# Two six-layer windowed-attention stacks around a linear-attention block

A Trainium2 kernel in Tile, and a series of changes to it. Each change is traced through the code, then its result is given.

`ffn_module` runs six layers of windowed attention with a gated feed-forward, twice, and `linear_module` runs a linear-attention block between the two runs. In each layer the tokens go in eight chunks of 256, and each chunk's stages are entered in `plan` by step and position, four steps to a chunk. The plan is sorted and emitted inside `with tc.manual_schedule():`, so later chunks are projected while earlier ones are in their softmax, and `feed_forward` advances one `yield` at a time on blocks of 512 tokens. TensorE writes eight PSUM banks shared by `ps_sim`, `ps_small` and `ps_ss`; VectorE and ScalarE evacuate them and, with GpSimd, combine the results in the `work` pool, and SP moves data between partitions. Semaphores are generated from the accesses, and a slot is given again only after all accessors of its earlier tile.

## The inputs

The reference program's inputs, by name, type and shape:

~~~text
L0_attn_x: float32 [1, 2048, 128]
L0_attn_norm1_g: float32 [128]
L0_attn_norm1_b: float32 [128]
L0_attn_qkv_w: float32 [384, 128]
L0_attn_proj_w: float32 [128, 128]
L0_attn_proj_b: float32 [128]
L0_attn_norm2_g: float32 [128]
L0_attn_norm2_b: float32 [128]
L0_attn_fc1_w: float32 [512, 128]
L0_attn_fc1_b: float32 [512]
L0_attn_fc2_w: float32 [128, 512]
L0_attn_fc2_b: float32 [128]
L0_ffn_Wqkv: float32 [6, 128, 3072]
L0_ffn_q_scale: float32 [6, 64]
L0_ffn_k_scale: float32 [6, 64]
L0_ffn_Wo: float32 [6, 1024, 128]
L0_ffn_ln_g: float32 [6, 128]
L0_ffn_ln_b: float32 [6, 128]
L0_ffn_W1: float32 [6, 128, 682]
L0_ffn_b1: float32 [6, 682]
L0_ffn_W2: float32 [6, 341, 128]
L0_ffn_b2: float32 [6, 128]
~~~

## The kernel

This version passes the check below.

~~~python
from contextlib import ExitStack
import concourse.bass as bass
import concourse.tile as tile
from concourse import mybir
from concourse._compat import with_exitstack
F32 = mybir.dt.float32
BF16 = mybir.dt.bfloat16
AF = mybir.ActivationFunctionType
ALU = mybir.AluOpType
AX = mybir.AxisListType
PSUM = bass.MemoryType.PSUM
P = 128
N = 2048
DEPTH = 6
HEADS = 16
DH = 64
INNER = HEADS * DH
WIN = 32
CH = 512
NCH = N // CH
AC = 256
NAC = N // AC
SQ = 64
SK = SQ + WIN
STEPS = 4
DI = 341
LASTI = DI - 2 * P
HID = 512
LN_EPS = 1e-5
@with_exitstack
def kernel_body(ctx: ExitStack, tc: tile.TileContext, a: dict, out: bass.AP):
    nc = tc.nc
    const = ctx.enter_context(tc.tile_pool(name="const", bufs=1))
    xo = const.tile([P, N], F32, name="xo")
    for c in range(NCH):
        nc.sync.dma_start(xo[:, c * CH : (c + 1) * CH], a["xT"][:, c * CH : (c + 1) * CH])
    rot = const.tile([P, 2, 3, AC], F32, name="rot")
    nc.sync.dma_start(rot.rearrange("p s r t -> p (s r t)"), a["rot"])
    qks = const.tile([P, DEPTH, 2, 2], F32, name="qks")
    nc.sync.dma_start(qks.rearrange("p l s h -> p (l s h)"), a["qks"])
    band = const.tile([P, 2, SK], BF16, name="band")
    nc.sync.dma_start(band, a["band"])
    ident_b = const.tile([P, P], BF16, name="ident_b")
    nc.sync.dma_start(ident_b, a["ident_b"])
    sq_consts = const.tile([P, 4, P], F32, name="sq_consts")
    nc.sync.dma_start(sq_consts, a["squares"])
    ident, hmask, sel_r, rot_m = (sq_consts[:, i, :] for i in range(4))
    sel = const.tile([P, 5, 32], F32, name="sel")
    nc.sync.dma_start(sel, a["sel"])
    lvec = const.tile([P, DEPTH, 9], F32, name="lvec")
    nc.sync.dma_start(lvec, a["lvec"])
    avec = const.tile([P, 10], F32, name="avec")
    nc.sync.dma_start(avec, a["avec"])
    mean_w = const.tile([P, P], F32, name="mean_w")
    nc.vector.memset(mean_w, 1.0 / P)
    eps_ln = const.tile([P, 1], F32, name="eps_ln")
    nc.vector.memset(eps_ln, LN_EPS)
    xa = const.tile([P, N + 1], F32, name="xa")
    xf = const.tile([P, N + 1], F32, name="xf")
    for t in (xa, xf):
        nc.gpsimd.memset(t[:, 0:1], 0.0)
    rnk = [const.tile([P, 2, P], F32, name=f"rnk{i}") for i in range(2)]
    for t in rnk:
        nc.gpsimd.memset(t, 0.0)
    def halves(t0, n):
        return ((slice(0, 64), slice(t0, t0 + n)), (slice(64, P), slice(t0 + 1, t0 + n + 1)))
    def mean_var(pool, ps, src, xc, nm):
        mean_ps = ps(f"mean_{nm}")
        nc.tensor.matmul(mean_ps, mean_w, src, start=True, stop=True)
        nc.vector.tensor_tensor(xc, src, mean_ps, ALU.subtract)
        sq = pool.tile([P, CH], F32, tag="lnsq", name=f"lnsq_{nm}", bufs=1)
        nc.scalar.activation(sq, xc, AF.Square)
        return sq
    def variances(sq, var):
        for j in range(4):
            nc.tensor.matmul(
                var[:, j : j + 1], sq[:, j * P : (j + 1) * P], mean_w[:, 0:1],
                start=True, stop=True,
            )
    def broadcast(ps, rstd, nm):
        rb = ps(f"rb_{nm}")
        for j in range(4):
            nc.tensor.matmul(
                rb[:, j * P : (j + 1) * P],
                rstd[:, j : j + 1].to_broadcast([P, P]),
                ident,
                start=True,
                stop=True,
            )
        return rb
    def layernorm(pool, ps, src, name, put):
        xc = pool.tile([P, N], F32, tag="xc", name=f"xc_{name}", bufs=1)
        var_ps = ps(f"var_{name}")
        for c in range(NCH):
            sq = mean_var(pool, ps, src(c), xc[:, c * CH : (c + 1) * CH], f"{name}_{c}")
            variances(sq, var_ps[:, 4 * c : 4 * c + 4])
        rstd = pool.tile([P, 4 * NCH], F32, tag="rstd", name=f"rstd_{name}", bufs=2)
        nc.scalar.activation(rstd, var_ps[:, 0 : 4 * NCH], AF.Sqrt, bias=eps_ln)
        nc.vector.reciprocal(rstd, rstd)
        for c in range(NCH):
            rb = broadcast(ps, rstd[:, 4 * c : 4 * c + 4], f"{name}_{c}")
            put(c, xc[:, c * CH : (c + 1) * CH], rb)
    def ffn_module(m, last):
        with ExitStack() as st:
            wp = st.enter_context(tc.tile_pool(name=f"w{m}", bufs=1))
            def load_qk(l, g):
                w = wp.tile([P, 4, P], F32, tag=f"wqk{g}", name=f"wqk{g}_{m}_{l}")
                nc.sync.dma_start(w, a["Wqk"][l].rearrange("p (g f) -> p g f", g=4)[:, g, :]
                                  .rearrange("p (u f) -> p u f", u=4))
                return w
            def load_v(l, j):
                w = wp.tile([P, CH], F32, tag=f"wv{j}", name=f"wv{j}_{m}_{l}")
                nc.sync.dma_start(w, a["Wv"][l, :, j * CH : (j + 1) * CH])
                return w
            def load_o(l):
                w = wp.tile([P, 8, P], F32, tag="wo", name=f"wo_{m}_{l}")
                nc.sync.dma_start(w, a["Wo"][l].rearrange("(c p) f -> p c f", p=P))
                return w
            def load_ffn(l):
                w1 = wp.tile([P, 2, DI], F32, tag="w1", name=f"w1_{m}_{l}")
                w2 = wp.tile([P, 3, P], F32, tag="w2", name=f"w2_{m}_{l}")
                nc.sync.dma_start(w1, a["W1"][l].rearrange("p (s f) -> p s f", s=2))
                nc.sync.dma_start(
                    w2[:, 0:2, :], a["W2"][l, 0 : 2 * P, :].rearrange("(c p) f -> p c f", p=P)
                )
                nc.sync.dma_start(w2[0:LASTI, 2, :], a["W2"][l, 2 * P : DI, :])
                return w1, w2
            wqk = [load_qk(0, g) for g in range(4)]
            wv = [load_v(0, j) for j in range(2)]
            wo = load_o(0)
            wf = load_ffn(0)
            with ExitStack() as ln:
                lp = ln.enter_context(tc.tile_pool(name=f"ln{m}", bufs=2))
                lps = ln.enter_context(tc.tile_pool(name=f"lps{m}", bufs=4, space=PSUM))
                def put(c, xc, rb):
                    for rows, cols in halves(c * CH, CH):
                        nc.vector.tensor_tensor(xa[rows, cols], xc[rows], rb[rows], ALU.mult)
                layernorm(
                    lp,
                    lambda nm: lps.tile([P, CH], F32, tag="s", name=nm),
                    lambda c: xo[:, c * CH : (c + 1) * CH],
                    f"o{m}",
                    put,
                )
            work = st.enter_context(tc.tile_pool(name=f"work{m}", bufs=2))
            ps_sim = st.enter_context(tc.tile_pool(name=f"ps_sim{m}", bufs=3, space=PSUM))
            ps_small = st.enter_context(tc.tile_pool(name=f"ps_small{m}", bufs=4, space=PSUM))
            ps_ss = st.enter_context(tc.tile_pool(name=f"ps_ss{m}", bufs=1, space=PSUM))
            def small(name):
                return ps_small.tile([P, CH], F32, tag="small", name=name)
            tabs = {}
            def tables(l, s):
                t = work.tile([P, 4, AC], F32, tag="tab", name=f"tab{s}_{m}_{l}", bufs=3)
                for i, (r, half) in enumerate(((0, 0), (1, 0), (2, 1), (0, 1))):
                    nc.gpsimd.tensor_scalar(
                        t[:, i, :], rot[:, s, r, :], qks[:, l, s, half : half + 1], None, ALU.mult
                    )
                tabs[l, s] = t
            chunks = {}
            def chunk(l, c):
                if (l, c) not in chunks:
                    chunks[l, c] = {"nm": f"{m}_{l}_{c}"}
                return chunks[l, c]
            def project(l, c, g, s):
                d = chunk(l, c)
                nm = f"{d['nm']}_{g}"
                if g == 0 and s == 0:
                    d["q"] = work.tile([P, 2, 4, AC], F32, tag="abq", name=f"abq_{nm}", bufs=1)
                if g % 2 == 0 and s == 1:
                    d["k", g // 2] = work.tile(
                        [P, 2, 2, AC], F32, tag="abk", name=f"abk_{nm}", bufs=3
                    )
                xs = xa[:, c * AC : (c + 1) * AC]
                ps = small(f"p{s}_{nm}")
                ps3 = ps.rearrange("p (u t) -> p u t", u=2)
                for u in range(2):
                    nc.tensor.matmul(
                        ps3[:, u, :], wqk[g][:, 2 * s + u, :], xs, start=True, stop=True
                    )
                prod = work.tile([P, 2, 2, AC], F32, tag="prod", name=f"prod{s}_{nm}", bufs=2)
                nc.vector.tensor_tensor(
                    prod,
                    ps3.unsqueeze(2).to_broadcast([P, 2, 2, AC]),
                    tabs[l, s].rearrange("p (u v) t -> p u v t", u=2),
                    ALU.mult,
                )
                sq = work.tile([P, 2, AC], F32, tag="sq", name=f"sq{s}_{nm}", bufs=4)
                nc.scalar.activation(sq, ps3, AF.Square)
                d["sq", g, s] = sq
                to = d["q"][:, :, g, :] if s == 0 else d["k", g // 2][:, :, g % 2, :]
                nc.gpsimd.tensor_tensor(to, prod[:, 0], prod[:, 1], ALU.add)
                if c == NAC - 1 and s == 1 and l + 1 < DEPTH:
                    wqk[g] = load_qk(l + 1, g)
            def square_sums(l, c, g):
                d = chunk(l, c)
                if g == 0:
                    d["ss"] = ps_ss.tile([P, CH], F32, tag="ss", name=f"ss_{d['nm']}")
                for u in range(4):
                    nc.tensor.matmul(
                        d["ss"][32 * u : 32 * u + 32, 0:AC],
                        sel[:, g, :],
                        d["sq", g, u // 2][:, u % 2, :],
                        start=(g == 0), stop=(g == 3),
                    )
            def values_proj(l, c, i):
                d = chunk(l, c)
                t, j = divmod(i, 2)
                ti = 2 * c + t
                nm = f"{d['nm']}_{i}"
                if j == 0:
                    d["v", t] = work.tile([P, INNER], F32, tag="v", name=f"v_{nm}", bufs=2)
                v = d["v", t]
                ps = small(f"pv_{nm}")
                nc.tensor.matmul(ps, xa[:, ti * P : (ti + 1) * P], wv[j], start=True, stop=True)
                nc.scalar.copy(v[:, j * CH : (j + 1) * CH], ps)
                if c == NAC - 1 and t == 1 and l + 1 < DEPTH:
                    wv[j] = load_v(l + 1, j)
            def values_windows(l, c, t):
                d = chunk(l, c)
                ti = 2 * c + t
                nm = f"{d['nm']}_{t}"
                v = d["v", t]
                ve = work.tile([SK, INNER], F32, tag="ve", name=f"ve_{nm}", bufs=2)
                vo = work.tile([SK, INNER], F32, tag="vo", name=f"vo_{nm}", bufs=2)
                if ti == 0:
                    nc.gpsimd.memset(ve[0:WIN, :], 0.0)
                else:
                    vp = d["v", 0] if t else chunks[l, c - 1]["v", 1]
                    nc.sync.dma_start(ve[0:WIN, :], vp[96:P, :])
                nc.sync.dma_start(ve[WIN:SK, :], v[0:64, :])
                nc.sync.dma_start(vo, v[WIN:P, :])
                d["vs", t] = (ve, vo)
            def gather_q(l, c):
                d = chunk(l, c)
                h = work.tile([P, 8, AC], F32, tag="hq", name=f"hq_{d['nm']}")
                d["hq"] = h
                for j in range(4):
                    for u in range(2):
                        r = 64 * (j % 2) + 32 * u
                        nc.sync.dma_start(
                            h[r : r + 32, j // 2 :: 2, :], d["q"][32 * j : 32 * j + 32, u]
                        )
            def gather_k(l, c, g2):
                d = chunk(l, c)
                if g2 == 0:
                    d["hk"] = work.tile([P, 8, WIN + AC], F32, tag="hk", name=f"hk_{d['nm']}")
                for j in range(4):
                    for u in range(2):
                        r = 64 * (j % 2) + 32 * u
                        first = 4 * g2 + j // 2
                        nc.sync.dma_start(
                            d["hk"][r : r + 32, first : first + 3 : 2, WIN:],
                            d["k", g2][32 * j : 32 * j + 32, u],
                        )
            def norms_a(l, c):
                d = chunk(l, c)
                nm = d["nm"]
                ss = work.tile([P, AC], F32, tag="ss", name=f"sss_{nm}", bufs=1)
                nc.vector.tensor_copy(ss, d["ss"][:, 0:AC])
                d["sss"] = ss
            def norms_b(l, c):
                d = chunk(l, c)
                nm, ss = d["nm"], d["sss"]
                nt = small(f"nt_{nm}")
                for t in range(2):
                    nc.tensor.matmul(
                        nt[:, 32 * t : 32 * t + 32], ss[:, t * P : (t + 1) * P], sel[:, 4, :],
                        start=True, stop=True,
                    )
                n = work.tile([P, 2, 2, HEADS], F32, tag="n", name=f"n_{nm}", bufs=1)
                nc.vector.tensor_scalar(
                    n.rearrange("p t s h -> p (t s h)"), nt[:, 0:64], 1e-24, None, ALU.max
                )
                d["n"] = n
            def norms_c(l, c):
                d = chunk(l, c)
                nm, n = d["nm"], d["n"]
                nc.scalar.activation(n, n, AF.Sqrt)
                rq = work.tile([P, 2, HEADS], F32, tag="rq", name=f"rq_{nm}", bufs=2)
                nc.vector.reciprocal(rq, n[:, :, 0, :])
                d["rq"] = rq
                rk = rnk[c % 2]
                nc.vector.reciprocal(
                    rk.rearrange("p t (g r) -> p t g r", g=4)[:, :, :, 0:4],
                    n[:, :, 1, :].rearrange("p t (g j) -> p t g j", g=4),
                )
            def spread_norms(l, c):
                d = chunk(l, c)
                nm = d["nm"]
                rt = small(f"rt_{nm}")
                for t in range(2):
                    nc.tensor.transpose(rt[:, t * P : (t + 1) * P], rnk[c % 2][:, t, :], ident)
                rts = work.tile([P, AC], F32, tag="rts", name=f"rts_{nm}", bufs=1)
                nc.vector.tensor_copy(rts, rt[:, 0:AC])
                d["rts"] = rts
            def scale_keys(l, c, g2):
                d = chunk(l, c)
                nm, rts = d["nm"], d["rts"]
                rs = [small(f"r_{nm}_{2 * g2 + i}") for i in range(2)]
                for i in range(2):
                    rows = slice(32 * (2 * g2 + i), 32 * (2 * g2 + i) + 32)
                    nc.tensor.matmul(
                        rs[i][:, 0:AC], sel_r[rows, :], rts[rows, :], start=True, stop=True
                    )
                for i in range(2):
                    k = d["k", g2][:, :, i, :]
                    nc.vector.tensor_tensor(
                        k, k, rs[i][:, 0:AC].unsqueeze(1).to_broadcast([P, 2, AC]), ALU.mult
                    )
                gather_k(l, c, g2)
            def earlier_keys(l, c):
                d = chunk(l, c)
                first = d["hk"][:, :, 0:WIN]
                if c == 0:
                    nc.gpsimd.memset(first, 0.0)
                    return
                ps = small(f"pk_{d['nm']}")
                ps3 = ps[:, 0 : 8 * WIN].rearrange("p (h t) -> p h t", h=8)
                nc.tensor.matmul(
                    ps3, rot_m, chunks[l, c - 1]["hk"][:, :, AC:], start=True, stop=True
                )
                nc.scalar.copy(first, ps3)
            def similarities(l, c, step):
                d = chunk(l, c)
                t, h8 = divmod(step, 2)
                nm = f"{d['nm']}_{step}"
                mask = band[:, 0 if 2 * c + t == 0 else 1, :].unsqueeze(1).to_broadcast([P, 4, SK])
                sims = [ps_sim.tile([P, CH], F32, tag="sim", name=f"sim_{nm}_{p}") for p in range(2)]
                sims = [s[:, 0 : 4 * SK].rearrange("p (i k) -> p i k", k=SK) for s in sims]
                for par in range(2):
                    nc.tensor.matmul(
                        sims[par], ident_b, mask, start=True, stop=False, skip_group_check=True
                    )
                for i in range(4):
                    for s in range(2):
                        for par in range(2):
                            rows = slice(64 * par, 64 * par + 64)
                            at = t * P + SQ * s
                            nc.tensor.matmul(
                                sims[par][SQ * s : SQ * s + SQ, i, :],
                                d["hq"][rows, 4 * h8 + i, at : at + SQ],
                                d["hk"][rows, 4 * h8 + i, at : at + SK],
                                start=False, stop=True, skip_group_check=True,
                            )
                d["sims", step] = sims
                st8 = work.tile([P, 2, 2, 4], F32, tag="st8", name=f"st8_{nm}", bufs=3)
                d["st8", step] = st8
                rq = d["rq"][:, t, 8 * h8 : 8 * h8 + 8].rearrange("p (i r) -> p r i", r=2)
                for par in range(2):
                    nc.vector.tensor_reduce(
                        st8[:, 0, par, :], sims[par], AX.X, ALU.max, negate=True
                    )
                    nc.vector.tensor_tensor(
                        st8[:, 0, par, :], st8[:, 0, par, :], rq[:, par, :], ALU.mult
                    )
            def exponentials(l, c, step, par):
                d = chunk(l, c)
                t, h8 = divmod(step, 2)
                if par == 0:
                    d["e", step] = work.tile(
                        [P, 2, 4, SK], F32, tag="e", name=f"e_{d['nm']}_{step}", bufs=3
                    )
                e, st8 = d["e", step], d["st8", step]
                rq = d["rq"][:, t, 8 * h8 : 8 * h8 + 8].rearrange("p (i r) -> p r i", r=2)
                for i in range(4):
                    nc.scalar.activation(
                        e[:, par, i, :], d["sims", step][par][:, i, :], AF.Exp,
                        bias=st8[:, 0, par, i : i + 1],
                        scale=rq[:, par, i : i + 1],
                        accum_out=st8[:, 1, par, i : i + 1],
                    )
            def normalised(l, c, step):
                d = chunk(l, c)
                st8 = d["st8", step]
                nc.vector.reciprocal(st8[:, 1], st8[:, 1])
                ef = d["e", step].rearrange("p r i k -> p (r i) k")
                nc.gpsimd.tensor_tensor(
                    ef, ef,
                    st8[:, 1].rearrange("p r i -> p (r i)").unsqueeze(2).to_broadcast([P, 8, SK]),
                    ALU.mult,
                )
            def transposed(l, c, step, par):
                d = chunk(l, c)
                nm = f"{d['nm']}_{step}"
                if par == 0:
                    d["eT", step] = work.tile([SK, 8, P], F32, tag="eT", name=f"eT_{nm}")
                te = small(f"te_{nm}_{par}")
                te3 = te.rearrange("p (i q) -> p i q", q=P)
                for i in range(4):
                    nc.tensor.transpose(te3[0:SK, i, :], d["e", step][:, par, i, :], ident)
                nc.vector.tensor_copy(d["eT", step][:, 4 * par : 4 * par + 4, :], te3[0:SK])
            def values(l, c, step):
                d = chunk(l, c)
                t, h8 = divmod(step, 2)
                nm = f"{d['nm']}_{step}"
                if h8 == 0:
                    d["oT", t] = work.tile([P, 8, P], F32, tag="oT", name=f"oT_{nm}", bufs=3)
                av = small(f"av_{nm}")
                av3 = av.rearrange("p (i q) -> p i q", q=P)
                for i in range(4):
                    for s in range(2):
                        for par in range(2):
                            h = 8 * h8 + 2 * i + par
                            nc.tensor.matmul(
                                av3[64 * par : 64 * par + 64, i, SQ * s : SQ * s + SQ],
                                d["vs", t][s][:, h * DH : (h + 1) * DH],
                                d["eT", step][:, 4 * par + i, SQ * s : SQ * s + SQ],
                                start=True, stop=True,
                            )
                nc.scalar.copy(d["oT", t][:, 4 * h8 : 4 * h8 + 4, :], av3)
            def output(l, c, t):
                nonlocal wo
                d = chunk(l, c)
                y = small(f"y_{d['nm']}_{t}")
                for i in range(8):
                    nc.tensor.matmul(
                        y[:, 0:P], wo[:, i, :], d["oT", t][:, i, :], start=(i == 0), stop=(i == 7)
                    )
                for rows, cols in halves(c * AC + t * P, P):
                    nc.vector.tensor_tensor(xf[rows, cols], y[rows, 0:P], xa[rows, cols], ALU.add)
                if t == 1 and c == NAC - 1 and l + 1 < DEPTH:
                    wo = load_o(l + 1)
            def feed_forward(l, f):
                nonlocal wf
                nm = f"{m}_{l}_{f}"
                t0 = f * CH
                xc = work.tile([P, CH], F32, tag="xc", name=f"xc_{nm}", bufs=1)
                sq = mean_var(work, small, xf[:, t0 : t0 + CH], xc, nm)
                yield
                var = small(f"var_{nm}")
                variances(sq, var)
                yield
                rstd = work.tile([P, 4], F32, tag="rstd", name=f"rstd_{nm}", bufs=2)
                nc.scalar.activation(rstd, var[:, 0:4], AF.Sqrt, bias=eps_ln)
                nc.vector.reciprocal(rstd, rstd)
                yield
                rb = broadcast(small, rstd, nm)
                nc.vector.tensor_tensor(xc, xc, rb, ALU.mult)
                nc.gpsimd.tensor_scalar(
                    xc, xc, lvec[:, l, 0:1], lvec[:, l, 1:2], ALU.mult, ALU.add
                )
                yield
                w1, w2 = wf
                h = work.tile([P, 3, CH], F32, tag="h", name=f"h_{nm}", bufs=1)
                for j in range(3):
                    r = P if j < 2 else LASTI
                    ps = [small(f"pf_{nm}_{j}_{s}") for s in range(2)]
                    for s in (1, 0):
                        nc.tensor.matmul(
                            ps[s][:r], w1[:, s, j * P : j * P + r], xc, start=True, stop=True
                        )
                    gate = work.tile([P, CH], F32, tag="gate", name=f"gate_{nm}_{j}", bufs=1)
                    nc.scalar.activation(
                        gate[:r], ps[1][:r], AF.Gelu, bias=lvec[:r, l, 6 + j : 7 + j]
                    )
                    nc.vector.scalar_tensor_tensor(
                        h[:r, j, :], ps[0][:r], lvec[:r, l, 3 + j : 4 + j], gate[:r],
                        ALU.add, ALU.mult,
                    )
                    yield
                y = small(f"yf_{nm}")
                for j in range(3):
                    r = P if j < 2 else LASTI
                    nc.tensor.matmul(
                        y, w2[:r, j, :], h[:r, j, :], start=(j == 0), stop=(j == 2)
                    )
                for rows, cols in halves(t0, CH):
                    nc.vector.scalar_tensor_tensor(
                        xa[rows, cols], y[rows], lvec[rows, l, 2:3], xf[rows, cols],
                        ALU.add, ALU.add,
                    )
                if l + 1 == DEPTH:
                    at = slice(t0, t0 + CH)
                    for rows, cols in halves(t0, CH):
                        nc.vector.scalar_tensor_tensor(
                            xo[rows, at], xa[rows, cols], 0.5, xo[rows, at], ALU.mult, ALU.add
                        )
                    if last:
                        nc.sync.dma_start(out[:, at], xo[:, at])
                elif f == NCH - 1:
                    wf = load_ffn(l + 1)
            plan = {}
            def at(step, pos, fn, *args):
                plan.setdefault(step, []).append((pos, len(plan[step]) if step in plan else 0, fn, args))
            def more(gen):
                next(gen, None)
            per = STEPS * NAC
            for l in range(DEPTH):
                for c in range(NAC):
                    t0 = per * l + STEPS * c
                    if c == 0:
                        at(t0 - 10, 46, tables, l, 0)
                        at(t0 - 8, 46, tables, l, 1)
                    for g in range(4):
                        for s in range(2):
                            at(t0 - 7 + g, 20 + 2 * s, project, l, c, g, s)
                        at(t0 - 7 + g, 70, square_sums, l, c, g)
                        at(t0 - 3 + g, 50, values_proj, l, c, g)
                    for t in range(2):
                        at(t0 - 2 + 2 * t, 62, values_windows, l, c, t)
                    at(t0 - 3, 1, gather_q, l, c)
                    at(t0 - 3, 2, norms_a, l, c)
                    at(t0 - 3, 24, norms_b, l, c)
                    at(t0 - 2, 5, norms_c, l, c)
                    at(t0 - 2, 26, spread_norms, l, c)
                    at(t0 - 2, 52, scale_keys, l, c, 0)
                    at(t0 - 2, 58, scale_keys, l, c, 1)
                    at(t0 - 1, 56, earlier_keys, l, c)
                    for s in range(STEPS):
                        at(t0 + s, 10, similarities, l, c, s)
                        at(t0 + s, 12, exponentials, l, c, s, 0)
                        at(t0 + s, 25, exponentials, l, c, s, 1)
                        at(t0 + s, 45, normalised, l, c, s)
                        at(t0 + s + 1, 40, transposed, l, c, s, 0)
                        at(t0 + s + 1, 41, transposed, l, c, s, 1)
                        at(t0 + s + 1, 60, values, l, c, s)
                    for t in range(2):
                        at(t0 + 3 + 2 * t, 55, output, l, c, t)
                for f in range(NCH):
                    gen = feed_forward(l, f)
                    t0 = per * l + 8 * f
                    for step, pos in (
                        (10, 57), (11, 57), (11, 66), (12, 57),
                        (14, 57), (16, 57), (18, 57), (20, 57),
                    ):
                        at(t0 + step, pos, more, gen)
            with tc.manual_schedule():
                for step in sorted(plan):
                    for _, _, fn, args in sorted(plan[step], key=lambda it: it[:2]):
                        fn(*args)
    def linear_module():
        with ExitStack() as st:
            wp = st.enter_context(tc.tile_pool(name="wl", bufs=1))
            work = st.enter_context(tc.tile_pool(name="workl", bufs=2))
            ps_small = st.enter_context(tc.tile_pool(name="ps_l", bufs=7, space=PSUM))
            ps_kv = st.enter_context(tc.tile_pool(name="ps_kv", bufs=1, space=PSUM))
            x = xa
            def small(name):
                return ps_small.tile([P, CH], F32, tag="small", name=name)
            wqkv = wp.tile([P, 3 * P], F32, name="wl_qkv")
            nc.sync.dma_start(wqkv, a["qkv_wT"])
            wproj = wp.tile([P, P], F32, name="wl_proj")
            nc.sync.dma_start(wproj, a["proj_wT"])
            wf1 = wp.tile([P, HID], F32, name="wl_fc1")
            nc.sync.dma_start(wf1, a["fc1_wT"])
            wf2 = wp.tile([P, HID // P, P], F32, name="wl_fc2")
            nc.sync.dma_start(wf2, a["fc2_wT"].rearrange("(c p) f -> p c f", p=P))
            qT = wp.tile([P, N], F32, name="wl_qT")
            def elu1(dst, src, n, nm):
                lo = work.tile([P, CH], F32, tag="lo", name=f"lo_{nm}")
                lo = lo[:, 0:n]
                nc.vector.tensor_scalar(lo, src, 0.0, None, ALU.min)
                nc.scalar.activation(lo, lo, AF.Exp)
                nc.vector.scalar_tensor_tensor(dst, src, 0.0, lo, ALU.max, ALU.add)
            def put0(c, xc, rb):
                nc.vector.tensor_tensor(x[:, c * CH : (c + 1) * CH], xc, rb, ALU.mult)
            layernorm(work, small, lambda c: xo[:, c * CH : (c + 1) * CH], "ol", put0)
            kv_ps = ps_kv.tile([P, CH], F32, tag="kv", name="kv_ps")
            def put1(c, xc, rb):
                hn = work.tile([P, CH], F32, tag="hn", name=f"hn1_{c}")
                nc.vector.tensor_tensor(hn, xc, rb, ALU.mult)
                nc.gpsimd.tensor_scalar(hn, hn, avec[:, 0:1], avec[:, 1:2], ALU.mult, ALU.add)
                ps = small(f"plq_{c}")
                nc.tensor.matmul(ps, wqkv[:, 0:P], hn, start=True, stop=True)
                elu1(qT[:, c * CH : (c + 1) * CH], ps, CH, f"q{c}")
                for j in range(4):
                    ps = small(f"plkv_{c}_{j}")
                    nc.tensor.matmul(
                        ps[:, 0 : 2 * P], hn[:, j * P : (j + 1) * P], wqkv[:, P : 3 * P],
                        start=True, stop=True,
                    )
                    k = work.tile([P, P], F32, tag="lk", name=f"lk_{c}_{j}")
                    elu1(k, ps[:, 0:P], P, f"k{c}_{j}")
                    v = work.tile([P, P + 1], F32, tag="lv", name=f"lv_{c}_{j}")
                    nc.gpsimd.memset(v[:, P : P + 1], 1.0)
                    nc.scalar.copy(v[:, 0:P], ps[:, P : 2 * P])
                    first, final = c == 0 and j == 0, c == NCH - 1 and j == 3
                    nc.tensor.matmul(kv_ps[:, 0 : P + 1], k, v, start=first, stop=final)
            layernorm(work, small, lambda c: x[:, c * CH : (c + 1) * CH], "l1", put1)
            kv = wp.tile([P, P], F32, name="wl_kv")
            nc.vector.tensor_tensor(kv, kv_ps[:, 0:P], hmask, ALU.mult)
            ksum = wp.tile([P, 1], F32, name="wl_ksum")
            nc.vector.tensor_copy(ksum, kv_ps[:, P : P + 1])
            km = wp.tile([P, P], F32, name="wl_km")
            nc.vector.tensor_scalar(km, hmask, ksum, None, ALU.mult)
            for c in range(NCH):
                cols = slice(c * CH, (c + 1) * CH)
                num, den = small(f"pln_{c}"), small(f"pld_{c}")
                nc.tensor.matmul(num, kv, qT[:, cols], start=True, stop=True)
                nc.tensor.matmul(den, km, qT[:, cols], start=True, stop=True)
                z = work.tile([P, CH], F32, tag="z", name=f"z_{c}")
                nc.vector.tensor_scalar(z, den, 1e-6, None, ALU.add)
                nc.vector.reciprocal(z, z)
                nc.vector.tensor_tensor(z, num, z, ALU.mult)
                y = small(f"ply_{c}")
                nc.tensor.matmul(y, wproj, z, start=True, stop=True)
                nc.vector.scalar_tensor_tensor(
                    x[:, cols], y, avec[:, 2:3], x[:, cols], ALU.add, ALU.add
                )
            def put2(c, xc, rb):
                cols = slice(c * CH, (c + 1) * CH)
                hn = work.tile([P, CH], F32, tag="hn", name=f"hn2_{c}")
                nc.vector.tensor_tensor(hn, xc, rb, ALU.mult)
                nc.gpsimd.tensor_scalar(hn, hn, avec[:, 3:4], avec[:, 4:5], ALU.mult, ALU.add)
                h = work.tile([P, HID // P, CH], F32, tag="lh", name=f"lh_{c}")
                for j in range(HID // P):
                    ps = small(f"pl1_{c}_{j}")
                    nc.tensor.matmul(ps, wf1[:, j * P : (j + 1) * P], hn, start=True, stop=True)
                    nc.scalar.activation(h[:, j, :], ps, AF.Gelu, bias=avec[:, 6 + j : 7 + j])
                y = small(f"pl2_{c}")
                for j in range(HID // P):
                    nc.tensor.matmul(
                        y, wf2[:, j, :], h[:, j, :], start=(j == 0), stop=(j == HID // P - 1)
                    )
                res = work.tile([P, CH], F32, tag="res", name=f"res_{c}")
                nc.vector.scalar_tensor_tensor(
                    res, y, avec[:, 5:6], x[:, cols], ALU.add, ALU.add
                )
                nc.gpsimd.tensor_tensor(xo[:, cols], xo[:, cols], res, ALU.add)
            layernorm(work, small, lambda c: x[:, c * CH : (c + 1) * CH], "l2", put2)
    def no_earlier():
        nc.gpsimd.memset(xa[64:P, 0:1], 0.0)
    ffn_module(0, False)
    linear_module()
    no_earlier()
    ffn_module(1, True)
def _shape_constants():
    import ml_dtypes
    import numpy as np
    freqs = np.arange(0, DH, 2, dtype=np.float64)
    inv = 1.0 / 10000.0 ** (freqs / DH)
    base = (freqs + 0.4 * DH) / (1.4 * DH)
    t = np.arange(AC, dtype=np.float64)[None, :]
    ang = inv[:, None] * t
    scale = base[:, None] ** ((t - AC // 2) / (WIN // 2))
    cos, sin = np.cos(ang), np.sin(ang)
    rot = np.stack(
        [
            np.stack([8.0 * cos * scale, 8.0 * sin * scale, -8.0 * sin * scale], 1),
            np.stack([cos / scale, sin / scale, -sin / scale], 1),
        ],
        1,
    )
    rot = np.tile(rot.reshape(32, -1), (4, 1)).astype(np.float32)
    back = base ** (AC / (WIN // 2))
    c, s = np.diag(back * np.cos(AC * inv)), np.diag(back * np.sin(AC * inv))
    one = np.block([[c, -s], [s, c]])
    rot_m = np.kron(np.eye(2), one)
    i, j = np.arange(SQ)[:, None], np.arange(SK)[None, :]
    near = (j >= i) & (j <= i + WIN)
    usual = np.concatenate([near, near], 0)
    first = np.concatenate([near & (j >= WIN), near], 0)
    band = np.where(np.stack([first, usual], 1), 0.0, -(2.0**100)).astype(ml_dtypes.bfloat16)
    r = np.arange(P)
    sel_r = (r[:, None] % 32 == r[None, :] // 32).astype(np.float64)
    squares = np.stack(
        [r[:, None] == r[None, :], r[:, None] // 8 == r[None, :] // 8, sel_r, rot_m], 1
    ).astype(np.float32)
    sel = np.zeros((P, 5, 32), np.float32)
    for g in range(4):
        sel[r, g, 4 * g + r // 32] = 1.0
    for u in range(4):
        for h in range(HEADS):
            sel[32 * u + h, 4, HEADS * (u // 2) + h] = 1.0
    return {
        "rot": rot,
        "band": band,
        "ident_b": np.eye(P).astype(ml_dtypes.bfloat16),
        "squares": squares,
        "sel": sel,
    }
def _laid_out(i):
    import numpy as np
    g = {k: np.asarray(v) for k, v in i.items()}
    a = _shape_constants()
    a["xT"] = g["L0_attn_x"][0].T
    w = g["L0_ffn_Wqkv"]
    qk = w[:, :, : 2 * INNER].reshape(DEPTH, P, 2, 4, 4, 2, 32)
    a["Wqk"] = qk.transpose(0, 1, 3, 2, 5, 4, 6).reshape(DEPTH, P, 2 * INNER)
    a["Wv"] = w[:, :, 2 * INNER :]
    a["Wo"] = g["L0_ffn_Wo"]
    a["W1"], a["W2"] = g["L0_ffn_W1"], g["L0_ffn_W2"]
    qks = np.stack([g["L0_ffn_q_scale"], g["L0_ffn_k_scale"]], 1).reshape(DEPTH, 2, 2, 32)
    a["qks"] = np.tile(qks.transpose(3, 0, 1, 2).reshape(32, -1), (4, 1))
    b1 = np.zeros((DEPTH, 6, P), np.float32)
    for s in range(2):
        for j in range(3):
            r = P if j < 2 else LASTI
            at = s * DI + j * P
            b1[:, 3 * s + j, :r] = g["L0_ffn_b1"][:, at : at + r]
    lvec = [g["L0_ffn_ln_g"][:, None], g["L0_ffn_ln_b"][:, None], g["L0_ffn_b2"][:, None], b1]
    a["lvec"] = np.concatenate(lvec, 1).transpose(2, 0, 1)
    names = ["norm1_g", "norm1_b", "proj_b", "norm2_g", "norm2_b", "fc2_b"]
    avec = [g[f"L0_attn_{n}"][None] for n in names] + [g["L0_attn_fc1_b"].reshape(HID // P, P)]
    a["avec"] = np.concatenate(avec, 0).T
    a["qkv_wT"], a["proj_wT"] = g["L0_attn_qkv_w"].T, g["L0_attn_proj_w"].T
    a["fc1_wT"], a["fc2_wT"] = g["L0_attn_fc1_w"].T, g["L0_attn_fc2_w"].T
    return {k: np.ascontiguousarray(v) for k, v in a.items()}
def kernel(**inputs):
    import numpy as np
    import concourse.bacc as bacc
    from concourse.bass_utils import run_bass_kernel_spmd
    nc = bacc.Bacc("TRN2", target_bir_lowering=False, num_devices=1)
    arrays, aps = {}, {}
    for name, v in _laid_out(inputs).items():
        arrays[f"in_{name}"] = v
        aps[name] = nc.dram_tensor(
            f"in_{name}", v.shape, mybir.dt.from_np(v.dtype), kind="ExternalInput"
        ).ap()
    out = nc.dram_tensor("out_xT", (P, N), F32, kind="ExternalOutput").ap()
    with tile.TileContext(nc) as tc:
        kernel_body(tc, aps, out)
    r = run_bass_kernel_spmd(nc, [arrays], core_ids=[0])
    return np.ascontiguousarray(r.results[0]["out_xT"].T)[None]
~~~

## The check

Each version is built for the chip and then run in the instruction-level simulator with its race detector on. The run must end, and the outputs must be finite and agree with the reference within bounds. A version can fail by a data race (a PSUM bank conflict among them), a semaphore race, a deadlock, NaN or inf, wrong values, a read of memory that it has not written, or a refusal by the build. The simulator fills memory that was never written with NaN and refuses most reads of bytes that still belong to an earlier tile. Tile gives a tile its slot at its first write; tiles of one tag take their slots in the order in which the code first writes them, while other ready work may be reordered; a deadlock over slots is found when the kernel is built.

## Change 1, to the kernel above

~~~diff
--- before.py
+++ after.py
@@ -143,8 +143,8 @@
                     put,
                 )
             work = st.enter_context(tc.tile_pool(name=f"work{m}", bufs=2))
-            ps_sim = st.enter_context(tc.tile_pool(name=f"ps_sim{m}", bufs=3, space=PSUM))
-            ps_small = st.enter_context(tc.tile_pool(name=f"ps_small{m}", bufs=4, space=PSUM))
+            ps_sim = st.enter_context(tc.tile_pool(name=f"ps_sim{m}", bufs=2, space=PSUM))
+            ps_small = st.enter_context(tc.tile_pool(name=f"ps_small{m}", bufs=5, space=PSUM))
             ps_ss = st.enter_context(tc.tile_pool(name=f"ps_ss{m}", bufs=1, space=PSUM))
             def small(name):
                 return ps_small.tile([P, CH], F32, tag="small", name=name)
@@ -424,7 +424,7 @@
                 nonlocal wf
                 nm = f"{m}_{l}_{f}"
                 t0 = f * CH
-                xc = work.tile([P, CH], F32, tag="xc", name=f"xc_{nm}", bufs=1)
+                xc = work.tile([P, CH], F32, tag="xc", name=f"xc_{nm}", bufs=2)
                 sq = mean_var(work, small, xf[:, t0 : t0 + CH], xc, nm)
                 yield
                 var = small(f"var_{nm}")
@@ -500,17 +500,17 @@
                         at(t0 - 2 + 2 * t, 62, values_windows, l, c, t)
                     at(t0 - 3, 1, gather_q, l, c)
                     at(t0 - 3, 2, norms_a, l, c)
-                    at(t0 - 3, 24, norms_b, l, c)
-                    at(t0 - 2, 5, norms_c, l, c)
-                    at(t0 - 2, 26, spread_norms, l, c)
-                    at(t0 - 2, 52, scale_keys, l, c, 0)
-                    at(t0 - 2, 58, scale_keys, l, c, 1)
-                    at(t0 - 1, 56, earlier_keys, l, c)
+                    at(t0 - 3, 31, norms_b, l, c)
+                    at(t0 - 2, 23, norms_c, l, c)
+                    at(t0 - 2, 42, spread_norms, l, c)
+                    at(t0 - 2, 59, scale_keys, l, c, 0)
+                    at(t0 - 1, 5, scale_keys, l, c, 1)
+                    at(t0 - 1, 58, earlier_keys, l, c)
                     for s in range(STEPS):
-                        at(t0 + s, 10, similarities, l, c, s)
-                        at(t0 + s, 12, exponentials, l, c, s, 0)
-                        at(t0 + s, 25, exponentials, l, c, s, 1)
-                        at(t0 + s, 45, normalised, l, c, s)
+                        at(t0 + s, 25, similarities, l, c, s)
+                        at(t0 + s, 30, exponentials, l, c, s, 0)
+                        at(t0 + s, 51, exponentials, l, c, s, 1)
+                        at(t0 + s, 56, normalised, l, c, s)
                         at(t0 + s + 1, 40, transposed, l, c, s, 0)
                         at(t0 + s + 1, 41, transposed, l, c, s, 1)
                         at(t0 + s + 1, 60, values, l, c, s)
@@ -520,8 +520,8 @@
                     gen = feed_forward(l, f)
                     t0 = per * l + 8 * f
                     for step, pos in (
-                        (10, 57), (11, 57), (11, 66), (12, 57),
-                        (14, 57), (16, 57), (18, 57), (20, 57),
+                        (11, 57), (12, 57), (14, 24), (15, 57),
+                        (16, 57), (18, 57), (20, 57), (22, 57),
                     ):
                         at(t0 + step, pos, more, gen)
             with tc.manual_schedule():
~~~

The change re-splits the PSUM banks between `ps_sim` and `ps_small`, gives `feed_forward`'s `xc` a second buffer and moves the norm, softmax and `feed_forward` stages to later positions. Two things are to be checked: whether the `work` pool with two `xc` slots fits the SBUF left beside the other pools, and whether `xc` of one `feed_forward` keeps its slot until its last `w1` matmul.

`const` and the weight pool stay open beside `work`; the first layernorm's pool has closed. With each tile padded to 32 bytes per partition, `const` takes 37,088 bytes: `xo` 8,192, `xa` and `xf` 16,448, `rot` 6,144, `sq_consts` and both `rnk` 4,096, the rest 2,208. The weights take 20,672: four `wqk` 8,192, two `wv` 4,096, `wo` 4,096, `w1` 2,752, `w2` 1,536. The Trainium skill's page "SBUF — State Buffer" gives 224 − 16 = 208 KiB, 212,992 bytes, so no more than 155,232 remain.

`work` asks for `tab`, `abk`, `oT` 36,864; `prod`, `v`, `ve`, `vo`, `eT` 40,960; `hq`, `hk` 34,816; `abq`, `sq` 16,384; `e` 9,216; `h` 6,144; `lnsq`, `gate` 4,096; `ss`, `rts` 2,048; `n`, `rq`, `st8`, `rstd` 768; and `xc`, now 2 × 2,048, 4,096. The sum is 155,392.

The last `w1` matmuls read `xc` at step +20. The next two blocks write theirs at +19 and +27, so two slots keep the order. The pool itself exceeds the space left.

Verdict: the build refuses it.

Result: the version was refused by the build.

~~~text
ValueError: Not enough space for pool "work0" with 151.75 kb per partition, max_allocated=0 in MemoryType.SB. There was 151.4375 kb per partition left
  Pool allocated at kernel.py:145
  line 712, in kernel: kernel_body(tc, aps, out)
~~~

## Change 2, to the kernel above

~~~diff
--- before.py
+++ after.py
@@ -143,8 +143,8 @@
                     put,
                 )
             work = st.enter_context(tc.tile_pool(name=f"work{m}", bufs=2))
-            ps_sim = st.enter_context(tc.tile_pool(name=f"ps_sim{m}", bufs=3, space=PSUM))
-            ps_small = st.enter_context(tc.tile_pool(name=f"ps_small{m}", bufs=4, space=PSUM))
+            ps_sim = st.enter_context(tc.tile_pool(name=f"ps_sim{m}", bufs=2, space=PSUM))
+            ps_small = st.enter_context(tc.tile_pool(name=f"ps_small{m}", bufs=5, space=PSUM))
             ps_ss = st.enter_context(tc.tile_pool(name=f"ps_ss{m}", bufs=1, space=PSUM))
             def small(name):
                 return ps_small.tile([P, CH], F32, tag="small", name=name)
@@ -500,17 +500,17 @@
                         at(t0 - 2 + 2 * t, 62, values_windows, l, c, t)
                     at(t0 - 3, 1, gather_q, l, c)
                     at(t0 - 3, 2, norms_a, l, c)
-                    at(t0 - 3, 24, norms_b, l, c)
-                    at(t0 - 2, 5, norms_c, l, c)
-                    at(t0 - 2, 26, spread_norms, l, c)
-                    at(t0 - 2, 52, scale_keys, l, c, 0)
-                    at(t0 - 2, 58, scale_keys, l, c, 1)
-                    at(t0 - 1, 56, earlier_keys, l, c)
+                    at(t0 - 3, 31, norms_b, l, c)
+                    at(t0 - 2, 23, norms_c, l, c)
+                    at(t0 - 2, 42, spread_norms, l, c)
+                    at(t0 - 2, 59, scale_keys, l, c, 0)
+                    at(t0 - 1, 5, scale_keys, l, c, 1)
+                    at(t0 - 1, 58, earlier_keys, l, c)
                     for s in range(STEPS):
-                        at(t0 + s, 10, similarities, l, c, s)
-                        at(t0 + s, 12, exponentials, l, c, s, 0)
-                        at(t0 + s, 25, exponentials, l, c, s, 1)
-                        at(t0 + s, 45, normalised, l, c, s)
+                        at(t0 + s, 25, similarities, l, c, s)
+                        at(t0 + s, 30, exponentials, l, c, s, 0)
+                        at(t0 + s, 51, exponentials, l, c, s, 1)
+                        at(t0 + s, 56, normalised, l, c, s)
                         at(t0 + s + 1, 40, transposed, l, c, s, 0)
                         at(t0 + s + 1, 41, transposed, l, c, s, 1)
                         at(t0 + s + 1, 60, values, l, c, s)
@@ -520,8 +520,8 @@
                     gen = feed_forward(l, f)
                     t0 = per * l + 8 * f
                     for step, pos in (
-                        (10, 57), (11, 57), (11, 66), (12, 57),
-                        (14, 57), (16, 57), (18, 57), (20, 57),
+                        (11, 57), (12, 57), (14, 24), (15, 57),
+                        (16, 57), (18, 57), (20, 57), (22, 57),
                     ):
                         at(t0 + step, pos, more, gen)
             with tc.manual_schedule():
~~~

The change moves one PSUM bank from `ps_sim` to `ps_small` and places the norm, softmax and `feed_forward` stages at later positions in the plan. Two things are to be checked: whether `ps_small` serves every stage written while `var` waits for its `AF.Sqrt`, and whether the last matmul reading `xc` comes before the next `feed_forward` first writes `xc`.

`var` is written at step +12 and read by `AF.Sqrt` at step +14, position 24. It holds one of five `small` slots, and every call between them reads its own tiles, two at most, so that place holds.

`feed_forward` first writes `xc` at step +11 and reads it in its third `w1` pair at +20, but the next block's first write is at +19, and `xc` has `bufs=1`. In layer 0 the VectorE subtract for block 1, step 19, position 57, therefore waits for TensorE's matmuls at step 20, position 57.

Under `with tc.manual_schedule():` each engine keeps plan order; the Trainium skill's page "PSUM — Partial Sum Buffer" calls the ScalarE and VectorE queues strict FIFO. TensorE must first pass `similarities` of chunk 5, step 20, position 25. That reads `hk` columns 0 to 31, written by `nc.scalar.copy(first, ps3)` at step 19, position 58. ScalarE stands before that copy at `nc.scalar.activation(sq, xc, AF.Square)`, which needs the unwritten `xc`. VectorE waits for TensorE, TensorE for ScalarE, ScalarE for VectorE.

Verdict: it deadlocks.

Result: the version deadlocked.

~~~text
DeadlockException: Deadlock detected!
Tile xc_0_0_1_2686 (needed by I-2689, InstTensorTensor from kernel.py::70) is waiting for a slot of tag 'xc' of pool 'work0' (bufs=1); all of that tag's slots are held by xc_0_0_0_1736.
Tile ve_0_0_5_1_2816 (needed by I-2818, InstDMACopy from kernel.py::229) is waiting for a slot of tag 've' of pool 'work0' (bufs=2); all of that tag's slots are held by ve_0_0_4_1_2334, ve_0_0_5_0_2582.
If the tiles on a line above must be live at the same time, raise bufs= for their tag or give some of them another tag.
  line 711, in kernel: with tile.TileContext(nc) as tc:
~~~

## Change 3, to the kernel above

~~~diff
--- before.py
+++ after.py
@@ -276,7 +276,7 @@
                 d = chunk(l, c)
                 nm, n = d["nm"], d["n"]
                 nc.scalar.activation(n, n, AF.Sqrt)
-                rq = work.tile([P, 2, HEADS], F32, tag="rq", name=f"rq_{nm}", bufs=2)
+                rq = work.tile([P, 2, HEADS], F32, tag="rq", name=f"rq_{nm}", bufs=3)
                 nc.vector.reciprocal(rq, n[:, :, 0, :])
                 d["rq"] = rq
                 rk = rnk[c % 2]
~~~

The change raises the buffer count of the `rq` tag, which holds the reciprocal query norms, from two to three. Two things are to be checked: whether the SBUF left beside the `const` and weight pools holds the enlarged `work` pool, and whether `similarities` and `exponentials` read the `rq` of their own chunk before its slot is written again.

`rq` is `[P, 2, HEADS]` in F32, 128 bytes per partition, so its tag grows from 256 to 384 bytes. The other tags take 36,864 in `tab`, `abk`, `oT`; 40,960 in `prod`, `v`, `ve`, `vo`, `eT`; 34,816 in `hq`, `hk`; 16,384 in `abq`, `sq`; 9,216 in `e`; 6,144 in `h`; 6,144 in `xc`, `lnsq`, `gate`; 2,048 in `ss`, `rts`; 512 in `n`, `st8`, `rstd`. The total is 153,472. `const` holds 37,088 and the weights 20,672 of about 208 KiB, which leaves some 155,000 bytes, so the pool fits.

`norms_c` writes a chunk's `rq` at step `t0 - 2`, position 5. `similarities` reads `d["rq"]` at position 10 and `exponentials` at 12 and 25 of steps `t0` to `t0 + 3`. The following chunks write theirs at `t0 + 2`, `t0 + 6` and `t0 + 10`. The first of these needs another slot, which the tag has; the later ones stand after the last read, and each chunk keeps its own tile in `d`. Every read finds its own values.

Verdict: it passes the check.

Result: the version passed the check.

## Change 4, to the kernel above

~~~diff
--- before.py
+++ after.py
@@ -143,8 +143,8 @@
                     put,
                 )
             work = st.enter_context(tc.tile_pool(name=f"work{m}", bufs=2))
-            ps_sim = st.enter_context(tc.tile_pool(name=f"ps_sim{m}", bufs=3, space=PSUM))
-            ps_small = st.enter_context(tc.tile_pool(name=f"ps_small{m}", bufs=4, space=PSUM))
+            ps_sim = st.enter_context(tc.tile_pool(name=f"ps_sim{m}", bufs=2, space=PSUM))
+            ps_small = st.enter_context(tc.tile_pool(name=f"ps_small{m}", bufs=5, space=PSUM))
             ps_ss = st.enter_context(tc.tile_pool(name=f"ps_ss{m}", bufs=1, space=PSUM))
             def small(name):
                 return ps_small.tile([P, CH], F32, tag="small", name=name)
@@ -489,22 +489,22 @@
                 for c in range(NAC):
                     t0 = per * l + STEPS * c
                     if c == 0:
-                        at(t0 - 10, 46, tables, l, 0)
-                        at(t0 - 8, 46, tables, l, 1)
+                        at(t0 - 9, 46, tables, l, 0)
+                        at(t0 - 7, 46, tables, l, 1)
                     for g in range(4):
                         for s in range(2):
-                            at(t0 - 7 + g, 20 + 2 * s, project, l, c, g, s)
-                        at(t0 - 7 + g, 70, square_sums, l, c, g)
+                            at(t0 - 6 + g, 20 + 10 * s, project, l, c, g, s)
                         at(t0 - 3 + g, 50, values_proj, l, c, g)
+                        at(t0 - 6 + g, 70, square_sums, l, c, g)
                     for t in range(2):
                         at(t0 - 2 + 2 * t, 62, values_windows, l, c, t)
-                    at(t0 - 3, 1, gather_q, l, c)
-                    at(t0 - 3, 2, norms_a, l, c)
-                    at(t0 - 3, 24, norms_b, l, c)
-                    at(t0 - 2, 5, norms_c, l, c)
-                    at(t0 - 2, 26, spread_norms, l, c)
-                    at(t0 - 2, 52, scale_keys, l, c, 0)
-                    at(t0 - 2, 58, scale_keys, l, c, 1)
+                    at(t0 - 2, 1, gather_q, l, c)
+                    at(t0 - 2, 2, norms_a, l, c)
+                    at(t0 - 2, 15, norms_b, l, c)
+                    at(t0 - 2, 65, norms_c, l, c)
+                    at(t0 - 1, 5, spread_norms, l, c)
+                    at(t0 - 1, 15, scale_keys, l, c, 0)
+                    at(t0 - 1, 35, scale_keys, l, c, 1)
                     at(t0 - 1, 56, earlier_keys, l, c)
                     for s in range(STEPS):
                         at(t0 + s, 10, similarities, l, c, s)
~~~

The change moves a PSUM bank from `ps_sim` to `ps_small` and shifts the tables, projections, norms and key scaling to later points in the plan. Two things are to be checked: whether `gather_k` has read an `abk` tile before `project` needs its slot again, and whether both `exponentials` of a step have read their `sims` before the next `similarities` writes its two.

`project` first writes an `abk` tile at `g` 0 and at `g` 2 with `s` 1, which is position 30 of steps `t0 - 6` and `t0 - 4`. `scale_keys` calls `gather_k` on the two at step `t0 - 1`, positions 15 and 35. The next chunk lies four steps later, so it writes its first tile at `t0 - 2` and its second at `t0`, both at position 30. From `t0 - 2` three tiles are live, and the tag has `bufs=3`. The fourth write stands after both gathers, so it waits only for reads that the plan places before it.

`similarities` writes two `sims` at position 10 of a step, one 2 KiB bank each. `exponentials` reads them at positions 12 and 25 of the same step, with `rq` filled by `norms_c` at `t0 - 2`. The next `similarities` stands at position 10 of the following step, after both readers, so two slots serve every step. The pools take 2 + 5 + 1 = 8 banks, which is all of PSUM.

Verdict: it passes the check.

Result: the version passed the check.

## Change 5, on top of change 4

~~~diff
--- before.py
+++ after.py
@@ -143,8 +143,8 @@
                     put,
                 )
             work = st.enter_context(tc.tile_pool(name=f"work{m}", bufs=2))
-            ps_sim = st.enter_context(tc.tile_pool(name=f"ps_sim{m}", bufs=2, space=PSUM))
-            ps_small = st.enter_context(tc.tile_pool(name=f"ps_small{m}", bufs=5, space=PSUM))
+            ps_sim = st.enter_context(tc.tile_pool(name=f"ps_sim{m}", bufs=3, space=PSUM))
+            ps_small = st.enter_context(tc.tile_pool(name=f"ps_small{m}", bufs=4, space=PSUM))
             ps_ss = st.enter_context(tc.tile_pool(name=f"ps_ss{m}", bufs=1, space=PSUM))
             def small(name):
                 return ps_small.tile([P, CH], F32, tag="small", name=name)
~~~

The change gives `ps_sim` three banks and `ps_small` four, keeping the shifted plan as it is. Two things are to be checked: whether four `small` slots cover the tiles live together around `scale_keys` and between `feed_forward`'s stages, and whether each step's two `sims` find free slots among three when `similarities` first writes them.

`spread_norms`, step `t0 - 1`, position 5, copies its `rt` out in the same call. `scale_keys`, at positions 15 and 35, takes two `small` tiles, writes both by matmul and reads both on VectorE before it returns. In `feed_forward` the mean, `rb`, each pair `pf` and the final `y` are read in the stage that writes them. Only `var` outlives its stage: it is written at step +11, position 57, and read by `AF.Sqrt` at position 66 of that step. Between these the plan has one call that takes a `small` tile, `values` at position 60. The plan thus needs two tiles at a time, and a request among four slots waits only for reads placed earlier.

`similarities` writes two `sims` at position 10, and `exponentials` reads them at 12 and 25 of that step. The next step's first `sims` can take the third slot and its second can take the slot whose reader stood at position 12 one step before. Both writes follow the reads they need. The banks sum to 3 + 4 + 1 = 8.

Verdict: it passes the check.

Result: the version passed the check.

## Change 6, to the kernel above

~~~diff
--- before.py
+++ after.py
@@ -394,7 +394,7 @@
                 t, h8 = divmod(step, 2)
                 nm = f"{d['nm']}_{step}"
                 if h8 == 0:
-                    d["oT", t] = work.tile([P, 8, P], F32, tag="oT", name=f"oT_{nm}", bufs=3)
+                    d["oT", t] = work.tile([P, 8, P], F32, tag="oT", name=f"oT_{nm}", bufs=2)
                 av = small(f"av_{nm}")
                 av3 = av.rearrange("p (i q) -> p i q", q=P)
                 for i in range(4):
~~~

The change lowers the buffer count of the `oT` tag, which holds the attention outputs, from three to two. Two things are to be checked: whether `output` has read an `oT` tile before `values` first writes the tile that takes its slot, and whether both `values` steps of a tile have filled its eight columns of heads before `output` reads it.

`values` creates an `oT` tile when `h8` is 0, so tile `t` of a chunk is first written by the copy in `values` for step `2 * t`, at plan step `t0 + 2 * t + 1`, position 60. `output` reads tile `t` at step `t0 + 3 + 2 * t`, position 55. For tile 0 that is a write at `t0 + 1` and a read at `t0 + 3`, position 55; tile 1 is first written at `t0 + 3`, position 60, and read at `t0 + 5`, position 55. The next chunk's tile 0 is first written at `t0 + 5`, position 60. Each read stands five positions before the next first write, so one tile is live in plan order and two slots suffice.

The second `values` of tile `t` stands at `t0 + 2 * t + 2`, position 60. The pair writes `4 * h8 : 4 * h8 + 4` for `h8` 0 and 1, which covers all eight columns. `output` loops over `range(8)` one step later and reads only columns that have been written.

Verdict: it passes the check.

Result: the version passed the check.

## Change 7, on top of change 5

~~~diff
--- before.py
+++ after.py
@@ -149,13 +149,15 @@
             def small(name):
                 return ps_small.tile([P, CH], F32, tag="small", name=name)
             tabs = {}
-            def tables(l, s):
-                t = work.tile([P, 4, AC], F32, tag="tab", name=f"tab{s}_{m}_{l}", bufs=3)
-                for i, (r, half) in enumerate(((0, 0), (1, 0), (2, 1), (0, 1))):
-                    nc.gpsimd.tensor_scalar(
-                        t[:, i, :], rot[:, s, r, :], qks[:, l, s, half : half + 1], None, ALU.mult
-                    )
-                tabs[l, s] = t
+            def tables(l):
+                t = work.tile([P, 2, 4, AC], F32, tag="tab", name=f"tab_{m}_{l}")
+                for s in range(2):
+                    for i, (r, half) in enumerate(((0, 0), (1, 0), (2, 1), (0, 1))):
+                        nc.gpsimd.tensor_scalar(
+                            t[:, s, i, :], rot[:, s, r, :], qks[:, l, s, half : half + 1],
+                            None, ALU.mult,
+                        )
+                tabs[l] = t
             chunks = {}
             def chunk(l, c):
                 if (l, c) not in chunks:
@@ -164,11 +166,9 @@
             def project(l, c, g, s):
                 d = chunk(l, c)
                 nm = f"{d['nm']}_{g}"
-                if g == 0 and s == 0:
-                    d["q"] = work.tile([P, 2, 4, AC], F32, tag="abq", name=f"abq_{nm}", bufs=1)
-                if g % 2 == 0 and s == 1:
-                    d["k", g // 2] = work.tile(
-                        [P, 2, 2, AC], F32, tag="abk", name=f"abk_{nm}", bufs=3
+                if g == 0:
+                    d["qk"[s]] = work.tile(
+                        [P, 2, 4, AC], F32, tag=f"ab{s}", name=f"ab{s}_{nm}", bufs=1
                     )
                 xs = xa[:, c * AC : (c + 1) * AC]
                 ps = small(f"p{s}_{nm}")
@@ -181,14 +181,13 @@
                 nc.vector.tensor_tensor(
                     prod,
                     ps3.unsqueeze(2).to_broadcast([P, 2, 2, AC]),
-                    tabs[l, s].rearrange("p (u v) t -> p u v t", u=2),
+                    tabs[l][:, s].rearrange("p (u v) t -> p u v t", u=2),
                     ALU.mult,
                 )
                 sq = work.tile([P, 2, AC], F32, tag="sq", name=f"sq{s}_{nm}", bufs=4)
                 nc.scalar.activation(sq, ps3, AF.Square)
                 d["sq", g, s] = sq
-                to = d["q"][:, :, g, :] if s == 0 else d["k", g // 2][:, :, g % 2, :]
-                nc.gpsimd.tensor_tensor(to, prod[:, 0], prod[:, 1], ALU.add)
+                nc.gpsimd.tensor_tensor(d["qk"[s]][:, :, g, :], prod[:, 0], prod[:, 1], ALU.add)
                 if c == NAC - 1 and s == 1 and l + 1 < DEPTH:
                     wqk[g] = load_qk(l + 1, g)
             def square_sums(l, c, g):
@@ -230,27 +229,17 @@
                 nc.sync.dma_start(ve[WIN:SK, :], v[0:64, :])
                 nc.sync.dma_start(vo, v[WIN:P, :])
                 d["vs", t] = (ve, vo)
-            def gather_q(l, c):
-                d = chunk(l, c)
-                h = work.tile([P, 8, AC], F32, tag="hq", name=f"hq_{d['nm']}")
-                d["hq"] = h
+            def gather(l, c, s):
+                d = chunk(l, c)
+                off = 0 if s == "q" else WIN
+                h = work.tile([P, 8, off + AC], F32, tag=f"h{s}", name=f"h{s}_{d['nm']}")
+                d["h" + s] = h
                 for j in range(4):
                     for u in range(2):
                         r = 64 * (j % 2) + 32 * u
                         nc.sync.dma_start(
-                            h[r : r + 32, j // 2 :: 2, :], d["q"][32 * j : 32 * j + 32, u]
-                        )
-            def gather_k(l, c, g2):
-                d = chunk(l, c)
-                if g2 == 0:
-                    d["hk"] = work.tile([P, 8, WIN + AC], F32, tag="hk", name=f"hk_{d['nm']}")
-                for j in range(4):
-                    for u in range(2):
-                        r = 64 * (j % 2) + 32 * u
-                        first = 4 * g2 + j // 2
-                        nc.sync.dma_start(
-                            d["hk"][r : r + 32, first : first + 3 : 2, WIN:],
-                            d["k", g2][32 * j : 32 * j + 32, u],
+                            h[r : r + 32, j // 2 :: 2, off:],
+                            d[s][32 * j : 32 * j + 32, u],
                         )
             def norms_a(l, c):
                 d = chunk(l, c)
@@ -303,11 +292,12 @@
                         rs[i][:, 0:AC], sel_r[rows, :], rts[rows, :], start=True, stop=True
                     )
                 for i in range(2):
-                    k = d["k", g2][:, :, i, :]
+                    k = d["k"][:, :, 2 * g2 + i, :]
                     nc.vector.tensor_tensor(
                         k, k, rs[i][:, 0:AC].unsqueeze(1).to_broadcast([P, 2, AC]), ALU.mult
                     )
-                gather_k(l, c, g2)
+                if g2 == 1:
+                    gather(l, c, "k")
             def earlier_keys(l, c):
                 d = chunk(l, c)
                 first = d["hk"][:, :, 0:WIN]
@@ -422,6 +412,7 @@
                     wo = load_o(l + 1)
             def feed_forward(l, f):
                 nonlocal wf
+                w1, w2 = wf
                 nm = f"{m}_{l}_{f}"
                 t0 = f * CH
                 xc = work.tile([P, CH], F32, tag="xc", name=f"xc_{nm}", bufs=1)
@@ -440,7 +431,6 @@
                     xc, xc, lvec[:, l, 0:1], lvec[:, l, 1:2], ALU.mult, ALU.add
                 )
                 yield
-                w1, w2 = wf
                 h = work.tile([P, 3, CH], F32, tag="h", name=f"h_{nm}", bufs=1)
                 for j in range(3):
                     r = P if j < 2 else LASTI
@@ -489,8 +479,7 @@
                 for c in range(NAC):
                     t0 = per * l + STEPS * c
                     if c == 0:
-                        at(t0 - 9, 46, tables, l, 0)
-                        at(t0 - 7, 46, tables, l, 1)
+                        at(max(t0 - 16, -8), 80, tables, l)
                     for g in range(4):
                         for s in range(2):
                             at(t0 - 6 + g, 20 + 10 * s, project, l, c, g, s)
@@ -498,7 +487,7 @@
                         at(t0 - 6 + g, 70, square_sums, l, c, g)
                     for t in range(2):
                         at(t0 - 2 + 2 * t, 62, values_windows, l, c, t)
-                    at(t0 - 2, 1, gather_q, l, c)
+                    at(t0 - 2, 1, gather, l, c, "q")
                     at(t0 - 2, 2, norms_a, l, c)
                     at(t0 - 2, 15, norms_b, l, c)
                     at(t0 - 2, 65, norms_c, l, c)
~~~

The change merges the rotary tables into one tile per layer, keeps queries and keys in single-buffered `ab0` and `ab1` with one shared `gather`, and unpacks `wf` when `feed_forward` starts. Two things are to be checked: whether `gather` has read a chunk's `ab1` before the next chunk's `project` first writes it, and whether `w1` and `w2` are layer `l`'s tiles when unpacked.

`ab1` has `bufs=1`, and its last reader is `gather(l, c, "k")`, called in `scale_keys` only `if g2 == 1:`, at step `t0 - 1`, position 35. The next chunk's `project` first writes `ab1` at its `g` 0, `s` 1, step `t0 - 2`, position 30. In layer 0 the GpSimd add for chunk 1 thus waits at step −2 for a gather of chunk 0 written at step −1.

The Trainium skill's page "PSUM — Partial Sum Buffer" calls GpSimdE and VectorE queues strict FIFO, and `tc.manual_schedule()` keeps plan order. The held add leaves its `prod` unread. `g` 1, `s` 0 fills the second `prod` slot at step −1, position 20, its add queued behind. `g` 1, `s` 1 at position 30 finds both slots held, so VectorE stops. The multiplications in `scale_keys` at position 35, which `gather` needs, stand behind it. GpSimd waits for the gather, the gather for VectorE, VectorE for GpSimd.

`w1, w2 = wf` is a second fault: layer 1's first block unpacks at step 42, before `load_ffn` at 44, but step −2 comes first.

Verdict: it deadlocks.

Result: the version deadlocked.

~~~text
DeadlockException: Deadlock detected!
Tile ab1_0_0_1_0_325 (needed by I-333, InstTensorTensor from kernel.py::190) is waiting for a slot of tag 'ab1' of pool 'work0' (bufs=1); all of that tag's slots are held by ab1_0_0_0_0_222.
Tile prod1_0_0_1_1_373 (needed by I-374, InstTensorTensor from kernel.py::181) is waiting for a slot of tag 'prod' of pool 'work0' (bufs=2); all of that tag's slots are held by prod0_0_0_1_1_365, prod1_0_0_1_0_329.
If the tiles on a line above must be live at the same time, raise bufs= for their tag or give some of them another tag.
  line 700, in kernel: with tile.TileContext(nc) as tc:
~~~
